# A change to a kernel

A Trainium2 kernel in raw Bass for eight cores. Each change is traced through the code before it is run; then its result is given, and at the end why.

## The inputs

From the reference program:

~~~python
kernel_name = 'mk_recurrent_d2_jaxref_r8_a1a90c'
~~~

The reference program's inputs, by name, type and shape, before any split over the cores:

~~~text
L0_attn_x: float32 [4, 1024, 128]
L0_attn_g1: float32 [128]
L0_attn_b1: float32 [128]
L0_attn_Wqkv_a: float32 [128, 384]
L0_attn_bqkv_a: float32 [384]
L0_attn_Wp_a: float32 [128, 128]
L0_attn_bp_a: float32 [128]
L0_attn_Wqkv_s: float32 [128, 384]
L0_attn_bqkv_s: float32 [384]
L0_attn_Wo_s: float32 [128, 128]
L0_attn_bo_s: float32 [128]
L0_attn_Wo: float32 [128, 128]
L0_attn_bo: float32 [128]
L0_attn_gm: float32 [128]
L0_attn_bm: float32 [128]
L0_attn_W1: float32 [128, 512]
L0_attn_b1m: float32 [512]
L0_attn_W2: float32 [512, 128]
L0_attn_b2m: float32 [128]
L0_ffn_W_fc: float32 [512, 128]
L0_ffn_ln_w: float32 [512]
L0_ffn_ln_b: float32 [512]
L0_ffn_W_proj: float32 [128, 512]
L1_attn_wq: float32 [1024, 128]
L1_attn_wk: float32 [1024, 128]
L1_attn_wv: float32 [1024, 128]
L1_attn_wo: float32 [128, 1024]
L1_ffn_w_gate: float32 [352, 128]
L1_ffn_w_up: float32 [352, 128]
L1_ffn_w_down: float32 [128, 352]
~~~

## The kernel

This version passes the check below. Parts that the changes do not touch are left out, as marked.

~~~python
from contextlib import ExitStack
import numpy as np
import concourse.bass as bass
from concourse import mybir
F32 = mybir.dt.float32
F32R = mybir.dt.float32r
BF16 = mybir.dt.bfloat16
I32 = mybir.dt.int32
ALU = mybir.AluOpType
ACT = mybir.ActivationFunctionType
X = mybir.AxisListType.X
NB, L, C = 1, 1024, 128
NCORES, NSEQ = 8, 4
P = 128
T = L // P
H0, E0 = 16, 8
GH = 4
HH = 2 * GH
H1, E1 = 16, 64
FF, FB = 512, 4
# ... lines 21 to 26 left out
C_ID, C_KLE, C_JGT, C_BLK, C_CAUS, C_SELA, C_SELB, C_HM, C_HMS, C_H4, C_PICK = (
    0, 128, 256, 384, 512, 768, 896, 1024, 1032, 1040, 1044)
C_N = 1046
# ... lines 30 to 36 left out
JOBS = (
# ... lines 38 to 41 left out
    + [("xnT", "v", 1), ("v0", "v", 3), ("v1", "v", 2),
# ... lines 43 to 60 left out
    def __init__(self, sem, per_seq, before=0):
        self.sem, self.per_seq, self.before = sem, per_seq, before
# ... lines 63 to 109 left out
def program(nc, x, head_w, wv_t, wo_t, wtab, vtab, rtab, ctab, w_gate, w_up, w_down, out):
    with ExitStack() as ctx:
# ... lines 112 to 115 left out
        def sig(name, per_seq, before=0):
            return Signal(sem(name), per_seq, before)
        cst = sb("cst", [P, C_N])
        vec = sb("vec", [P, V_N])
        row = sb("row", [P, R_N])
        ident = cst[:, C_ID:C_ID + P]
        hmask = cst[:, C_HM:C_HM + HH]
        hmask_s = cst[:, C_HMS:C_HMS + HH]
        gmask = cst[:, C_H4:C_H4 + GH]
        ident_b = sb("ident_b", [P, P], BF16)
        causal_b = sb("causal_b", [P, 2 * P], BF16)
        sel = [cst[:, C_SELA:C_SELA + P], cst[:, C_SELB:C_SELB + P]]
# ... lines 128 to 143 left out
        hst = sb("hst", [P, 5, T])
        xnT = sb("xnT", [P, L])
# ... lines 146 to 154 left out
        wstage = ((xn[:, :, :].rearrange("p t c -> p (t c)"), slice(0, T * C)), (wdn_rest[:, :], slice(T * C, WN)))
# ... lines 156 to 158 left out
        probs = sb("probs", [P, 12 * 512])
        quarter = [probs[:, k * 512:(k + 1) * 512].rearrange("p (j r) -> p j r", j=GH) for k in range(12)]
        am = quarter[0:8]
        pr = quarter[0:3]
        whole = quarter[3:9]
        sum_flat = sumT[:, :].rearrange("p (k j r) -> p k j r", k=2, j=GH)
        own_p = quarter[9:12] + [sum_flat[:, k, :, :] for k in range(2)]
        nmx = sb("nmx", [P, 4, GH])
# ... lines 167 to 179 left out
        qfm = [w[:, k * GH:(k + 1) * GH, :] for k in range(2) for w in (x1, s0, gate)]
        with ExitStack() as layer0:
# ... lines 182 to 184 left out
            wfc = wts[:, W_FC:W_FC + FF]
# ... lines 186 to 192 left out
            hid = big0[:, :].rearrange("p (t n) -> p t n", t=T)
# ... lines 194 to 196 left out
            rdenT, qf, kf, z0, z1, z2, z3, zfree, ktok_, state_ = (work[:, k * L:(k + 1) * L] for k in range(10))
# ... lines 198 to 205 left out
            own_p = own_p + [linT[:, 0:GH * P].rearrange("p (j r) -> p j r", j=GH)]
# ... lines 207 to 237 left out
        def bank(n):
            return pair[n // 2][:, n % 2, :]
        def jflat(name):
            where = JOBS[JOB[name]][2]
            return bank(int(where[1])) if isinstance(where, str) else flat(where)
# ... lines 243 to 250 left out
        tern_ready = sem("ternary_ready")
# ... lines 252 to 273 left out
        win_exp = sig("win_exp", 32)
        win_tr = sig("win_tr", 32)
        win_w = sig("win_probsT", 32)
        win_own = sig("win_own_masked", 32)
# ... lines 278 to 288 left out
        qfm_ready = sig("qfm_ready", T)
        win_pv = sig("win_pv", T)
        win_whole_used = sig("win_probsT_used", T)
        win_out = sig("win_out", T)
        lin_a = sig("lin_a", 32)
        lin_am = sig("lin_masked_by_vector", 24)
        lin_raw = sig("lin_copied", T)
        lin_own = sig("lin_masked_by_gpsimd", T)
        lin_padded = sig("lin_values_padded", T)
        lin_pv = sig("lin_pv", T)
# ... lines 299 to 302 left out
        rdl_full = sig("lin_rden_transposed", 2)
        rdl_out = sig("lin_rdenT_ready", 2)
        lin_out = sig("lin_out", T)
        fc_full = sig("fc_filled", T)
        fc_gelu = sig("fc_gelu", T)
# ... lines 308 to 352 left out
        def drained(eng, b, name):
            k = JOB[name]
            eng.wait_ge(*(by_v if JOBS[k][1] == "v" else by_a)(b, drained_count(k)))
        def pad_window(ap, h):
            at = 24 + 32 * h - 8 * (h % GH)
# ... lines 358 to 363 left out
        def ring_bank(*use):
            return bank(RING_BANKS[RING_AT[use] % 3])
# ... lines 366 to 391 left out
        def _(sp):
# ... lines 393 to 400 left out
            drained(sp, 0, "QT3")
            sp.dma_start(hw[:, :, :, :], head_w).then_inc(hw_in, 16)
            sp.wait_ge(xb_ready.sem, 1)
            drained(sp, 0, "xnT")
# ... lines 405 to 413 left out
        def _(pool):
# ... lines 415 to 426 left out
            def rstd_half(k, a):
                at = slice(4 * a, 4 * a + 4)
# ... lines 429 to 436 left out
            for k, w in enumerate((W_FC, W_PROJ)):
# ... lines 438 to 442 left out
                pool.tensor_tensor(m, above, below, ALU.subtract).then_inc(tern_ready, 1)
            for b in range(NB):
                pool.wait_ge(row_in, 16)
                drained(pool, b, "xaT")
                pool.tensor_tensor(xa[:, :, :], xn[:, :, :], row[:, R_BO:R_BO + C].unsqueeze(1)
                                   .broadcast_to([P, T, C]), ALU.add).then_inc(xb_ready.sem, 1)
                def mask_queries(n):
                    if n == 0:
                        pool.wait_ge(*feat(b, 2))
                    if n >= 6:
                        pool.wait_ge(*lin_a(b, 4 * (n - 5)))
                    pool.tensor_tensor(qfm[n % 6], qf[:, n * P:(n + 1) * P].unsqueeze(1).broadcast_to([P, GH, P]),
                                       gmask.unsqueeze(2).broadcast_to([P, GH, P]), ALU.mult)\
                        .then_inc(qfm_ready.sem, 1)
                def pad_values(n):
                    if n == 0:
                        drained(pool, b, "v1")
                    if n >= 2:
                        pool.wait_ge(*win_pv(b, n - 1))
# ... lines 462 to 466 left out
                def win_mask(u):
                    pool.wait_ge(*win_w(b, u + 1))
                    if u == 0:
                        pool.wait_ge(tern_ready, 2)
                    if u >= 6:
                        pool.wait_ge(*win_pv(b, (u - 6) // 4 + 1))
                    pool.tensor_tensor(own_p[u % 6], whole[u % 6],
                                       cst[:, C_KLE:C_KLE + P].unsqueeze(1).broadcast_to([P, GH, P]), ALU.mult)\
                        .then_inc(win_own.sem, 1)
# ... lines 476 to 483 left out
                def lin_values(n):
                    if n < 5:
                        pool.wait_ge(*win_pv(b, T - 1 if n < 2 else T))
                    else:
                        pool.wait_ge(*lin_pv(b, n - 4))
                    pool.tensor_copy(pad_heads(lin_pad[n % 5]), val[:, n, C:2 * C].rearrange("p (h e) -> p h e", e=E0))\
                        .then_inc(lin_padded.sem, 1)
                def lin_mask(n):
                    pool.wait_ge(*lin_raw(b, n + 1))
                    to = am[(4 * n + 3) % 8]
                    pool.tensor_tensor(to, to, cst[:, C_KLE:C_KLE + P].unsqueeze(1).broadcast_to([P, GH, P]), ALU.mult)\
                        .then_inc(lin_own.sem, 1)
                pad_values(0)
                for n in range(T):
# ... lines 498 to 505 left out
                    elif n == 6:
# ... lines 507 to 514 left out
                for n in range(T):
# ... lines 516 to 522 left out
                    if n == 5:
                        rstd(b, 2, hst[:, 4, :], hst[:, 3, :])
                for a in range(2):
                    rstd_half(3 + a, a)
                pick = [cst[:, C_PICK + k:C_PICK + k + 1] for k in range(2)]
# ... lines 528 to 538 left out
                def fp4_step(part, n):
# ... lines 540 to 549 left out
                    elif n == 1:
                        flink(pool.tensor_tensor(b3(fs_), b3(fs_), scale(0), ALU.mult))
                    elif n == 2:
                        flink(pool.tensor_scalar(fy_, fa_, 0.25, None, ALU.is_gt))
                    elif n < FP4_STEPS - 1:
# ... lines 555 to 557 left out
                        elif op == "add":
                            flink(pool.tensor_tensor(fz0[:, 0:size], fz0[:, 0:size], fz1[:, 0:size], ALU.add))
                        elif op == "sum":
                            flink(pool.tensor_tensor(fy_, fy_, fz0[:, 0:size], ALU.add))
                        elif op == "step":
# ... lines 563 to 582 left out
        def _(act):
            act.dma_start(vec[:, :], vtab).then_inc(vec_in, 16)
            act.dma_start(cst[:, :], ctab).then_inc(cst_in, 16)
# ... lines 586 to 589 left out
            for dst, src, n in ((ident_b, C_ID, P), (causal_b, C_CAUS, 2 * P)):
                act.activation(dst[:, :], cst[:, src:src + n], ACT.Copy).then_inc(set_a, 1)
# ... lines 592 to 594 left out
            for k, reps_of in enumerate(((0, 1), (2, 3), (0, 2), (1, 3))):
                to = pick_rep[:, k, :, :].rearrange("p t (g r e) -> p t g r e", r=4, e=E0)
                for rep in reps_of:
                    act.activation(to[:, :, :, rep, :], id4, ACT.Copy).then_inc(reps, 1)
            for k, w in enumerate((W_FC, W_PROJ)):
                act.activation(gate[:, 4 * k:4 * k + 4, :].rearrange("p t c -> p (t c)"), wts[:, w:w + FF], ACT.Abs,
                               accum_out=rsum[:, k:k + 1]).then_inc(abs_sums, 1)
            act.wait_ge(set_v, 5)
            for b in range(NB):
# ... lines 604 to 610 left out
                    act.activation(neg_part[:, :], jflat(job), ACT.Relu, bias=minus_bias, scale=-scale)\
                       .then_inc(feat_neg.sem, 1)
                    act.activation(pos_part[:, :], jflat(job), ACT.Relu, bias=bias, scale=scale).then_inc(by_a.sem, 1)
                    act.wait_ge(*feat_neg(b, 1 if job == "ks" else 2))
                    act.activation(neg_part[:, :], neg_part[:, :], ACT.Exp, scale=-1.0).then_inc(feat_exp.sem, 1)
                def split_hi_part(name, hi, bias):
                    full(name)
                    act.activation(hi[:, :], jflat(name), ACT.Identity, bias=bias).then_inc(split_hi.sem, 1)
                def copy_rep(name, dst):
                    full(name)
                    act.activation(dst[:, :], jflat(name), ACT.Copy).then_inc(by_a.sem, 1)
                split_hi_part("ka", ka_hi, vec[:, V_BKA:V_BKA + 1])
                split_hi_part("qa", qa_hi, bqa_s[:, 0:1])
                features("ks", z2, z3, vec[:, V_BKS:V_BKS + 1], bks_neg[:, 0:1], 1.0)
                copy_rep("KT0", KT[0])
                copy_rep("KT2", KT[2])
                features("qs", z0, z1, bqs_s[:, 0:1], bqs_neg[:, 0:1], WIN_SCALE)
                copy_rep("QT0", QT[0])
                copy_rep("QT2", QT[2])
                def win_whole(u):
                    act.wait_ge(*win_tr(b, u + 1))
                    if u >= 6:
                        act.wait_ge(*win_whole_used(b, (u - 6) // 4 + 1))
                        act.wait_ge(*win_own(b, u - 5))
                    act.activation(whole[u % 6].rearrange("p j r -> p (j r)"), bank(6), ACT.Copy).then_inc(win_w.sem, 1)
                def win_exps(u):
                    act.wait_ge(*win_max(b, u + 1))
                    if u >= 3:
                        act.wait_ge(*win_tr(b, u - 2))
                    S = pair[u % 3][:, :, :].rearrange("p a n -> p (a n)").rearrange("p (j k) -> p j k", j=GH)
                    for j in range(GH):
                        ins = act.activation(pr[u % 3][:, j, :], S[:, j, P:2 * P], ACT.Exp, bias=nmx[:, u % 4, j:j + 1])
                    ins.then_inc(win_exp.sem, 1)
                win_exps(0)
                win_exps(1)
                for n in range(T):
                    for k in range(4):
                        win_whole(4 * n + k)
                        if 4 * n + 2 + k < 4 * T:
                            win_exps(4 * n + 2 + k)
                    if n in (1, 2):
# ... lines 652 to 666 stand in the diff
                    ins = act.activation(h_sq[t], hid[:, t, :], ACT.Square, bias=hst[:, 1, t:t + 1],
                                         accum_out=hst[:, 2, t:t + 1])
                    if t == T - 1:
                        ins.then_inc(hid_sq.sem, 1)
                def hidden_norm(t):
                    act.activation(hid[:, t, :], hid[:, t, :], ACT.Identity, bias=hst[:, 0, t:t + 1],
                                   scale=hst[:, 4, t:t + 1]).then_inc(hid_norm_a.sem, 1)
                def drain_sumT(a):
# ... lines 675 to 686 stand in the diff
                            hidden_squares(t)
                    if n == 6:
                        act.wait_ge(*hid_shift(b, 1))
                        hidden_norm(0)
                    if n == 7:
                        drain_sumT(0)
                        for t in range(1, 4):
                            hidden_norm(t)
                def drain_fT(f, a):
                    full(f"fT_{f}{a}")
                    act.activation(hidT[:, f, a * 512:(a + 1) * 512], jflat(f"fT_{f}{a}"), ACT.Identity,
                                   bias=vec[:, V_LNB + f:V_LNB + f + 1],
                                   scale=vec[:, V_LNW + f:V_LNW + f + 1]).then_inc(by_a.sem, 1)
                def ln_squares(k, src):
                    act.wait_ge(*ln_mean(b, k + 1))
                    for t in range(4 * (k % 2), 4 * (k % 2) + 4):
                        ins = act.activation(tmp[:, t, :], src[:, t, :], ACT.Square, bias=st[:, 1, t:t + 1],
                                             accum_out=st[:, 6, t:t + 1])
                    ins.then_inc(ln_sq.sem, 1)
                drain_sumT(1)
                ln_squares(0, s0)
                for f in range(FB):
                    drain_fT(f, 0)
                ln_squares(1, s0)
                for f in range(FB):
                    drain_fT(f, 1)
                act.wait_ge(wstage_in, 16 * 6)
                for dst, func in ((fa, ACT.Abs), (fs, ACT.Sign)):
                    for src, at in wstage:
                        ins = act.activation(dst[:, at], src, func)
                    ins.then_inc(fp4_abs, 1)
                for a in range(2):
                    full(f"ffn{a}")
                    act.activation(gate[:, 4 * a:4 * a + 4, :], jtiles(f"ffn{a}"), ACT.Silu).then_inc(by_a.sem, 1)
                for a in range(2):
                    full(f"hT{a}")
                    act.activation(xaT[:, a * 512:(a + 1) * 512], jflat(f"hT{a}"), ACT.Identity,
                                   bias=vec[:, V_BM:V_BM + 1], scale=vec[:, V_GM:V_GM + 1]).then_inc(by_a.sem, 1)
                for a in range(2):
                    for f in range(FB):
                        full(f"w1_{f}{a}")
                        act.activation(h1T[:, f, a * 512:(a + 1) * 512], jflat(f"w1_{f}{a}"), ACT.Gelu,
                                       bias=vec[:, V_B1M + f:V_B1M + f + 1]).then_inc(by_a.sem, 1)
                def weights_part(n):
                    act.wait_ge(g_full, n + 1)
                    act.activation(wqkT[:, n // 2, 4 * (n % 2):4 * (n % 2) + 4, :].rearrange("p h c -> p (h c)"),
                                   bank((1, 2, 6, 7)[n]), ACT.Copy).then_inc(g_ready, 1)
                def drain_x1T(a):
                    full(f"x1T{a}")
                    act.activation(xnT[:, a * 512:(a + 1) * 512], jflat(f"x1T{a}"), ACT.Copy).then_inc(by_a.sem, 1)
# ... lines 737 to 745 left out
                act.activation(xqT, bank(6), ACT.Copy).then_inc(xq_ready, 1)
                def k_hi_part(i, a):
                    act.wait_ge(k_full, k_count(i, a))
                    act.activation(kT_hi[i % 2][:, a * 512:(a + 1) * 512], ring_bank("k", i, a), ACT.Copy)\
                       .then_inc(k_hi, 1)
                def q_hi_part(i):
                    act.wait_ge(q_full, i + 1)
                    act.activation(qT_hi[i % 2][:, :], ring_bank("q", i), ACT.Copy, scale=L1_SCALE).then_inc(q_hi, 1)
                def exp(i, n, h):
                    j = SLOTS[n]
                    act.wait_ge(s_max, (i * TQ + n) * 2 + h + 1)
                    act.activation(pb[2 * (i % 2) + h][:, P_AT[j]:P_AT[j] + WIDTH[j]], scores_of(j, h), ACT.Exp,
                                   bias=nm1[:, i % 2, h, j:j + 1], accum_out=dn1[:, i % 2, h, j:j + 1]).then_inc(s_exp, 1)
                def pt_part(p, g):
# ... lines 760 to 763 left out
                    act.activation(pt[n % NPT][0], ring_bank("t", p, g, 0), ACT.Copy).then_inc(t_a, 1)
                def v_part(m):
                    act.wait_ge(v_full, m + 1)
                    act.activation(vall[m // T][:, m % T, :, :].rearrange("p h e -> p (h e)"), ring_bank("v", m), ACT.Copy)\
                       .then_inc(v_by_a, 1)
                def rdenT_part(p):
# ... lines 770 to 772 left out
                    act.activation(rdT, ring_bank("rd", p), ACT.Copy).then_inc(rT_ready, 1)
# ... lines 774 to 783 left out
                def ffn_part(name):
# ... lines 785 to 788 left out
                    if name == "xqT":
                        act.activation(xaT[:, 0:TQ * P], src, ACT.Copy).then_inc(x_by_a, 1)
                    elif name[0] == "w":
                        k = int(name[1])
                        n = min(P, FI - k * P)
                        for a in range(2):
                            act.activation(wgT[:, a, k * P:k * P + n], src[:, a * P:a * P + n], ACT.Copy)
                        act.activation(wdT[0:n, k, :], src[0:n, 2 * P:3 * P], ACT.Copy).then_inc(x_by_a, 1)
                    elif name == "down":
                        act.activation(gate[:, 0:TQ, :], src.rearrange("p (t c) -> p t c", t=TQ), ACT.Silu).then_inc(x_by_a, 1)
                    elif name[0] == "g":
# ... lines 800 to 802 left out
                    else:
                        k = int(name[3])
                        n = min(P, FI - k * P)
                        act.activation(hqT[k][0:n, :], src[0:n, :], ACT.Copy).then_inc(x_by_a, 1)
# ... lines 807 to 857 left out
        def _(dve):
# ... lines 859 to 861 left out
            def bcm(ap, n):
                return ap.unsqueeze(1).broadcast_to([P, n, ap.shape[1]])
# ... lines 864 to 918 left out
            slink(dve.tensor_scalar(half[:, 0:2], bank(7)[:, 0:2], 1.0 / (FF * C), 1e-6, ALU.mult, ALU.add))
# ... lines 920 to 923 left out
            for b in range(NB):
# ... lines 925 to 940 left out
                    dve.scalar_tensor_tensor(ff[:, :], ee[:, :], 0.0001, pos_part[:, :], ALU.add, ALU.add)\
                       .then_inc(feat.sem, 1)
                split_lo_part(1, "ka", ka_lo, ka_hi, vec[:, V_BKA:V_BKA + 1])
                split_lo_part(2, "qa", qa_lo, qa_hi, bqa_s[:, 0:1])
                copy_rep("KT1", KT[1])
                copy_rep("KT3", KT[3])
                feature(1, z3, z2, kf)
                copy_rep("QT1", QT[1])
                copy_rep("QT3", QT[3])
                full("xnT")
                dve.tensor_copy(xnT[:, :], jflat("xnT")).then_inc(by_v.sem, 1)
                feature(2, z1, z0, qf)
                dve.wait_ge(row_in, 16)
                for k in range(2):
                    full(f"v{k}")
                    dve.tensor_tensor(val[:, 4 * k:4 * k + 4, :],
                                      jflat(f"v{k}").rearrange("p (t n) -> p t n", n=2 * C),
                                      bcm(row[:, R_BV:R_BV + 2 * C], 4), ALU.add).then_inc(by_v.sem, 1)
                def win_merge(u):
                    dve.wait_ge(*win_scores(b, u + 1))
                    S = pair[u % 3][:, :, :].rearrange("p a n -> p (a n)").rearrange("p (j k) -> p j k", j=GH)
                    before = S[:, :, 0:P] if u >= 4 else bcm(neg[:, :], GH)
                    own[0] += 1
                    dve.copy_predicated(S[:, :, P:2 * P], bcm(cst[:, C_JGT:C_JGT + P].bitcast(I32), GH), before)\
                       .then_inc(v_own, 1)
                    return own[0]
                def win_maxima(u, merged):
                    dve.wait_ge(v_own, setup_steps + merged)
                    S = pair[u % 3][:, :, :].rearrange("p a n -> p (a n)").rearrange("p (j k) -> p j k", j=GH)
                    dve.tensor_reduce(nmx[:, u % 4, :], S[:, :, P:2 * P], X, ALU.max, negate=True)\
                       .then_inc(win_max.sem, 1)
                def win_norm(n):
                    dve.wait_ge(*win_pv(b, n + 1))
                    link(dve.reciprocal(rden_w[:, :], bank(7)[:, P:2 * P]))
                    dve.tensor_tensor(winT[:, n * P:(n + 1) * P], bank(7)[:, 0:P], rden_w[:, :], ALU.mult)\
                       .then_inc(win_out.sem, 1)
                def kv_evac(k):
                    dve.wait_ge(*kv_full(b, k + 1))
                    m = 4 - k
                    dve.tensor_tensor(tmp[:, 4 * k:4 * k + m, :], bank(6)[:, 0:m * P].rearrange("p (t c) -> p t c", t=m),
# ... lines 981 to 991 stand in the diff
                        dve.tensor_tensor_scan(z0[:, :], kf[:, :], kf[:, :], 0.0, ALU.add, ALU.bypass)\
                           .then_inc(scan_out.sem, 1)
                    if n in (3, 4):
                        kv_evac(n - 3)
                    if n == 5:
                        dve.wait_ge(*den_full(b, 1))
# ... lines 998 to 1011 stand in the diff
                    if n == 0:
# ... lines 1013 to 1019 stand in the diff
                        lin_norm(n - 1)
                    if n == 2:
                        dve.wait_ge(wstage_in, 16 * 6)
                        fp4_scales(link, 0, xn[:, :, :], wdn_rest[:, :].unsqueeze(1))
                    if 1 <= n < 5:
                        at = slice(2 * n - 2, 2 * n)
                        dve.wait_ge(*fc_gelu(b, 2 * n))
                        dve.tensor_scalar(hst[:, 1, at], hst[:, 0, at], -1.0 / FF, None, ALU.mult)\
                           .then_inc(hid_mean.sem, 1)
                    if n == 5:
                        dve.wait_ge(*hid_sq(b, 1))
                        dve.tensor_scalar(hst[:, 3, :], hst[:, 2, :], 1.0 / FF, LN_EPS, ALU.mult, ALU.add)\
                           .then_inc(stat_in.sem, 1)
                    if n == 6:
                        dve.wait_ge(*rstd_out(b, 3))
                        dve.tensor_tensor(hst[:, 0, :], hst[:, 1, :], hst[:, 4, :], ALU.mult).then_inc(hid_shift.sem, 1)
                def half_of(a):
                    return slice(4 * a, 4 * a + 4)
                def ln_mean_part(src, a):
                    at = half_of(a)
                    link(dve.tensor_reduce(st[:, 0, at], src[:, at, :], X, ALU.add))
                    dve.tensor_scalar(st[:, 1, at], st[:, 0, at], -1.0 / C, None, ALU.mult).then_inc(ln_mean.sem, 1)
                def ln_var_part(k, a):
                    at = half_of(a)
                    dve.wait_ge(*ln_sq(b, k + 1))
                    dve.tensor_scalar(st[:, 2, at], st[:, 6, at], 1.0 / C, LN_EPS, ALU.mult, ALU.add)\
                       .then_inc(stat_in.sem, 1)
                def ln_norm_part(k, dst, src, a):
                    dve.wait_ge(*rstd_out(b, 4 + k))
                    for t in range(4 * a, 4 * a + 4):
                        ins = dve.tensor_scalar(dst[:, t, :], src[:, t, :], st[:, 1, t:t + 1], st[:, 3, t:t + 1],
                                                ALU.add, ALU.mult)
                    ins.then_inc(xn_ready.sem, 1)
                def mixed_part(a):
                    at = half_of(a)
                    full(f"mixed{a}")
                    dve.tensor_tensor(s0[:, at, :], jtiles(f"mixed{a}"), xa[:, at, :], ALU.add).then_inc(by_v.sem, 1)
                    drained(dve, b, f"mixed{a}")
                    ln_mean_part(s0, a)
                def gated_part(a):
                    at = half_of(a)
                    drained(dve, b, f"ffn{a}")
                    link(dve.tensor_tensor(tmp[:, at, :], s0[:, at, :], gate[:, at, :], ALU.mult))
                    link(dve.tensor_tensor(s0[:, at, :], tmp[:, at, :], xs[:, at, :], ALU.add))
                def mlp_part(a):
# ... lines 1065 to 1067 left out
                    drained(dve, b, f"mlp{a}")
                    link(dve.tensor_tensor(x1[:, at, :], tmp[:, at, :], s0[:, at, :], ALU.add))
                    ln_mean_part(x1, a)
                for t in range(4, T):
                    dve.tensor_scalar(hid[:, t, :], hid[:, t, :], hst[:, 1, t:t + 1], hst[:, 4, t:t + 1],
# ... lines 1073 to 1081 left out
                link(dve.tensor_tensor(s0[:, :, :], s0[:, :, :], bcm(row[:, R_B2:R_B2 + C], T), ALU.add))
# ... lines 1083 to 1091 left out
                def k_lo_part(i, a):
                    dve.wait_ge(k_hi, k_count(i, a))
                    at = slice(a * 512, (a + 1) * 512)
# ... lines 1095 to 1117 left out
                def out_part(p):
# ... lines 1119 to 1122 left out
                    dve.tensor_tensor(oT[p % 4], bank(6), rdT, ALU.mult).then_inc(o_ready, 1)
# ... lines 1124 to 1199 left out
        def _(pe):
            def mm(o, lhsT, rhs, start=True, stop=True, **kw):
                return pe.matmul(o, lhsT, rhs, start=start, stop=stop, **kw)
# ... lines 1203 to 1205 left out
            mm(bank(7)[:, 0:2], ones[:, :], rsum[:, :]).then_inc(set_pe, 1)
            for b in range(NB):
                def begin(name):
                    for k in before_on_banks(JOB[name]):
                        drained(pe, b, JOBS[k][0])
# ... lines 1211 to 1217 left out
                def wide(name, lhsT, rhs):
                    begin(name)
                    for a in range(2):
                        ins = mm(jflat(name)[:, a * 512:(a + 1) * 512], lhsT, rhs[:, a * 512:(a + 1) * 512])
# ... lines 1222 to 1224 left out
                drained(pe, b, "xaT")
                pe.wait_ge(qkv_in, 16)
                def replicate(name, t, k, hi, lo):
                    begin(name)
                    for a in range(2):
                        at = slice(a * 512, (a + 1) * 512)
                        mm(jflat(name)[:, at], pick_rep[:, k, t, :], hi[:, at], stop=False)
                        ins = mm(jflat(name)[:, at], pick_rep[:, k + 1, t, :], lo[:, at], start=False)
# ... lines 1233 to 1237 left out
                wide("ks", wts[:, W_QKVS + C:W_QKVS + 2 * C], xaT)
                pe.wait_ge(reps, 8)
                drained(pe, b, "ka")
                for t in range(4):
                    replicate(f"KT{t}", t, 2, ka_hi, ka_lo)
                wide("qs", wts[:, W_QKVS:W_QKVS + C], xaT)
                drained(pe, b, "qa")
                for t in range(4):
                    replicate(f"QT{t}", t, 0, qa_hi, qa_lo)
                transpose_tiles("xnT", xn)
                for k in range(2):
                    begin(f"v{k}")
                    for t in range(4 * k, 4 * k + 4):
                        for a, w in enumerate((W_QKVA, W_QKVS)):
                            at = (t % 4) * 2 * C + a * C
                            ins = mm(jflat(f"v{k}")[:, at:at + C], xaT[:, t * P:(t + 1) * P],
                                     wts[:, w + 2 * C:w + 3 * C])
                    end(ins)
                def win_qk(u):
                    n, g = u // 4, u % 4
                    if u < 3:
                        drained(pe, b, ("QT3", "xnT", "v1")[u])
                        if u == 0:
                            drained(pe, b, "QT2")
                    else:
                        pe.wait_ge(*win_exp(b, u - 2))
                    S = pair[u % 3][:, :, :].rearrange("p a n -> p (a n)").rearrange("p (j k) -> p j k", j=GH)
                    lo = (n - 1) * P if n else 0
                    rows = slice(32 * g, 32 * g + 32)
                    for j in range(GH):
                        ins = mm(S[:, j, (0 if n else P):2 * P], QT[j][rows, n * P:(n + 1) * P], KT[j][rows, lo:(n + 1) * P])
                    ins.then_inc(win_scores.sem, 1)
                def win_transpose(u):
                    pe.wait_ge(*win_exp(b, u + 1))
                    n = u // 4
                    if u == 0:
                        drained(pe, b, "v0")
                    elif u % 4 == 0 and n in (2, 3):
                        pe.wait_ge(*ktok_out(b, n - 1))
                    elif u % 4 == 0 and n in (4, 5):
# ... lines 1278 to 1285 stand in the diff
                        ins = pe.transpose(bank(6)[:, j * P:(j + 1) * P], pr[u % 3][:, j, :], ident)
                    ins.then_inc(win_tr.sem, 1)
                def win_sum(n, at, values, probs_of, first, last):
                    for j in range(GH):
                        for g in range(4):
                            ins = mm(bank(7)[32 * g:32 * g + 32, at:at + P], values(GH * g + j),
                                     probs_of[(4 * n + g) % 6][:, j, :], start=first and j == 0,
                                     stop=last and j == GH - 1, skip_group_check=True)
                    return ins
                def win_before(n):
                    pe.wait_ge(*win_w(b, 4 * n + 4))
                    pe.wait_ge(*v_padded(b, 2 * n + 1))
                    if n:
                        pe.wait_ge(*win_out(b, n))
                        win_sum(n, 0, lambda h: pad_window(v_pad[:, (n - 1) % 3, :], h), whole, True, False)
                def win_weights(n):
                    win_sum(n, P, lambda h: ones_pad[:, 24 - 8 * (h % GH):56 - 8 * (h % GH)], whole, n == 0, False)\
                        .then_inc(win_whole_used.sem, 1)
                def win_own_values(n):
                    pe.wait_ge(*win_own(b, 4 * n + 4))
# ... lines 1306 to 1321 stand in the diff
                        pe.wait_ge(*feat(b, 1))
                        for t in range(4 * (n - 1), 4 * n):
                            ins = pe.transpose(bank(6)[:, t % 4 * P:(t % 4 + 1) * P], kf[:, t * P:(t + 1) * P], ident)
                        ins.then_inc(ktok_full.sem, 1)
                    else:
                        pe.wait_ge(*ktok_out(b, 2))
# ... lines 1328 to 1333 stand in the diff
                    if n < T:
                        win_qk(4 * n + 2)
                        win_qk(4 * n + 3)
                        win_transpose(4 * n)
                    if n:
                        win_before(n - 1)
                    if n < T:
                        win_transpose(4 * n + 1)
                    if n + 1 < T:
                        win_qk(4 * n + 4)
                    if n:
                        win_weights(n - 1)
                    if n < T:
                        win_transpose(4 * n + 2)
                    if n + 1 < T:
                        win_qk(4 * n + 5)
                    if n:
# ... lines 1351 to 1370 stand in the diff
                        pe.wait_ge(*rdl_out(b, 2))
                    elif n == 1:
                        pe.wait_ge(*win_out(b, T))
                    else:
                        pe.wait_ge(*lin_out(b, n - 1))
                    if n:
                        pe.wait_ge(*state_step(b, n))
                        mm(o[:, 0:P], state[:, n, :], qf[:, n * P:(n + 1) * P], stop=False, skip_group_check=True)
                    pe.wait_ge(*lin_padded(b, n + 1))
                    pe.wait_ge(*lin_am(b, 3 * n + 3))
                    pe.wait_ge(*lin_own(b, n + 1))
                    for j in range(GH):
                        for g in range(4):
                            ins = mm(o[32 * g:32 * g + 32, 0:P], pad_window(lin_pad[n % 5], GH * g + j),
# ... lines 1385 to 1397 stand in the diff
                    at = slice(a * 512, (a + 1) * 512)
# ... lines 1399 to 1408 stand in the diff
                        pe.wait_ge(*fc_gelu(b, T))
                        projected(0)
                def mixed(a):
                    begin(f"mixed{a}")
                    drained(pe, b, f"sumT{a}")
                    for t in range(4 * a, 4 * a + 4):
                        ins = mm(jtiles(f"mixed{a}")[:, t % 4, :], sumT[:, t * P:(t + 1) * P], wts[:, W_O:W_O + C])
                    end(ins)
                def transpose_hidden(f, a):
                    begin(f"fT_{f}{a}")
                    pe.wait_ge(*(hid_norm_v if a else hid_norm_a)(b, 4))
                    for t in range(4 * a, 4 * a + 4):
                        ins = pe.transpose(jtiles(f"fT_{f}{a}")[:, t % 4, :], hid[:, t, f * P:(f + 1) * P], ident)
                    end(ins)
                def hidden_out(a):
                    begin(f"ffn{a}")
                    drained(pe, b, f"fT_3{a}")
                    for t in range(4 * a, 4 * a + 4):
                        for f in range(FB):
                            ins = mm(jtiles(f"ffn{a}")[:, t % 4, :], hidT[:, f, t * P:(t + 1) * P], wproj[:, f, :],
                                     start=(f == 0), stop=(f == FB - 1))
                    end(ins)
                def transpose_half(name, a, src, normed):
                    begin(f"{name}{a}")
                    pe.wait_ge(*xn_ready(b, normed))
                    for t in range(4 * a, 4 * a + 4):
                        ins = pe.transpose(jtiles(f"{name}{a}")[:, t % 4, :], src[:, t, :], ident)
                    end(ins)
                def mlp_in(f, a):
                    begin(f"w1_{f}{a}")
                    drained(pe, b, f"hT{a}")
                    end(mm(jflat(f"w1_{f}{a}"), wts[:, W_1 + f * P:W_1 + (f + 1) * P], xaT[:, a * 512:(a + 1) * 512]))
                def mlp_out(a):
                    begin(f"mlp{a}")
                    drained(pe, b, f"w1_3{a}")
                    for t in range(4 * a, 4 * a + 4):
                        for f in range(FB):
                            ins = mm(jtiles(f"mlp{a}")[:, t % 4, :], h1T[:, f, t * P:(t + 1) * P],
                                     wts[:, W_2 + f * P:W_2 + (f + 1) * P], start=(f == 0), stop=(f == FB - 1))
                    end(ins)
                mixed(0)
# ... lines 1450 to 1467 left out
                for n, at in enumerate((1, 2, 6, 7)):
                    for k in range(4):
                        at_p = 4 * (n % 2) + k
                        ins = pe.transpose(bank(at)[:, k * P:(k + 1) * P], hw[:, at_p, n // 2, :], ident)
                    ins.then_inc(g_full, 1)
                def take(*use):
                    at = RING_AT[use]
                    if at < 3:
                        drained(pe, b, f"x1T{min(at, 1)}")
# ... lines 1477 to 1480 left out
                def proj_k(i, a):
                    mm(take("k", i, a), wqkT[:, 1, i, :], xnT[:, a * 512:(a + 1) * 512]).then_inc(k_full, 1)
                def proj_q(i):
                    mm(take("q", i), wqkT[:, 0, i, :], xqT).then_inc(q_full, 1)
                def scores(i, *slots):
                    k = i % 2
                    for n in slots:
# ... lines 1488 to 1496 left out
                        y = slice(j * P, (j + 1) * P)
                        for at in range(0, w, 512):
                            to = min(w, at + 512)
                            for m, (q_part, k_part) in enumerate(((qT_hi, kT_hi), (qT_hi, kT_lo), (qT_lo, kT_hi))):
                                for h in range(2):
                                    rows = slice(E1 * h, E1 * h + E1)
                                    mm(scores_of(j, h)[:, at:to], q_part[k][rows, y], k_part[k][rows, at:to],
                                       start=(m == 0), stop=(m == 2), skip_group_check=True)
                        for h in range(2):
                            mm(scores_of(j, h)[:, w - 2 * P:w], ident_b[:, :], causal_b[:, :], start=False,
                               skip_group_check=True).then_inc(s_full, 1)
                def project_v(m):
# ... lines 1509 to 1511 left out
                    for k in range(2):
                        ins = mm(o[:, k * 256:(k + 1) * 256], xnT[:, t * P:(t + 1) * P],
# ... lines 1514 to 1532 left out
                def pv(p, g):
# ... lines 1534 to 1541 left out
                    for k, (kb, j0) in enumerate(GROUPS[g]):
                        to = at + (TQ - j0) * P
                        for h in range(2):
                            ins = mm(bank(6)[E1 * h:E1 * h + E1, j0 * P:TQ * P],
# ... lines 1546 to 1549 left out
                def project_out(half, *pairs):
                    o = ring_bank("out", half)
                    for p in pairs:
                        pe.wait_ge(o_ready, p + 1)
                        for t in range(TQ):
                            ins = mm(o[:, t * C:(t + 1) * C], oT[p % 4][:, t * P:(t + 1) * P], wo[:, p, :],
# ... lines 1556 to 1558 left out
                def ffn(name):
                    o = take("x", name)
                    if name == "down":
                        pe.wait_ge(x_by_a, X_BY_A.index("hqT2") + 1)
                        for t in range(TQ):
                            for k in range(3):
                                n = min(P, FI - k * P)
                                ins = mm(o[:, t * C:(t + 1) * C], hqT[k][0:n, t * P:(t + 1) * P], wdT[0:n, k, :],
                                         start=(k == 0), stop=(k == 2))
                    elif name == "xqT":
# ... lines 1569 to 1571 left out
                    elif name[0] == "w":
# ... lines 1573 to 1578 left out
                    elif name[0] in "gu":
# ... lines 1580 to 1582 left out
                        ins = mm(o[:, 0:FI], xaT[:, t * P:(t + 1) * P], wgT[:, "gu".index(name[0]), :])
# ... lines 1584 to 1590 left out
                def select_queries(*slots):
                    for j in slots:
                        for k in range(2):
                            ins = mm(bank(6)[:, j * P:(j + 1) * P], xn[:, 2 * j + k, :], sel[k], start=(k == 0), stop=(k == 1))
# ... lines 1595 to 1662 left out
def kernel(**inputs):
# ... lines 1664 to 1681 left out
    def ctab(half):
        first, second = one * (half == 0), one * (half == 1)
        tri, full = (f > p) * np.float32(NEG), np.full((P, P), np.float32(NEG))
        return np.concatenate([
# ... lines 1686 to 1689 left out
            (p % 32 // E0 == f[:, 0:GH]) * one, np.full((P, 1), first), np.full((P, 1), second)],
# ... lines 1691 to 1705 left out
~~~

## The check

Each version is built for the chip and then run in the instruction-level simulator with its race detector on. The run must end, and the outputs must be finite and agree with the reference within bounds. A version can fail by a data race, a semaphore race, a deadlock, NaN or inf, wrong values, a read of memory that it has not written, or a refusal by the build. The simulator fills memory that was never written with NaN and refuses most reads of bytes that still belong to an earlier tile. The race detector takes semaphore waits and drains, with what follows from them, as order. Queue order serves between TensorE's matmuls and transposes, except in the row-tile case below; on another engine it does not order a compute instruction's write after an earlier compute instruction's read, whatever the distance. It also counts as data races, when nothing orders them, two engines on one PSUM bank and 32-partition quadrant, reads included; two matmuls from different row tiles of one tiling mode into one bank and quadrant; and two Pool instructions in which different Q7 cores both read or both write the same 16 partitions, the cores being counted from each operand's start partition. A wait on an engine's compute instruction covers its earlier compute instructions. Most reads of SBUF or PSUM bytes last written under another tensor's name are refused, padding included.

## Change 1, to the kernel above

~~~diff
--- before.py
+++ after.py
@@ -652,15 +652,16 @@
                         act.wait_ge(*ktok_full(b, n))
                         act.activation(ktok[:, 4 * (n - 1):4 * n, :], bank(6).rearrange("p (t c) -> p t c", t=4), ACT.Copy)\
                            .then_inc(ktok_out.sem, 1)
-                    if n in (6, 7):
-                        act.wait_ge(*rdl_full(b, n - 5))
-                        act.activation(rdenT[:, (n - 6) * 512:(n - 5) * 512], bank(6), ACT.Copy).then_inc(rdl_out.sem, 1)
+                def lin_rden(k):
+                    act.wait_ge(*rdl_full(b, k + 1))
+                    act.activation(rdenT[:, k * 512:(k + 1) * 512], bank(6), ACT.Copy).then_inc(rdl_out.sem, 1)
+                lin_rden(0)
                 def lin_copy(n):
                     act.wait_ge(*lin_a(b, 4 * n + 4))
                     if n >= 2:
                         act.wait_ge(*lin_pv(b, n - 1))
                     elif n == 0:
-                        act.wait_ge(*win_pv(b, T))
+                        act.wait_ge(*win_whole_used(b, T))
                     act.activation(am[(4 * n + 3) % 8].rearrange("p j r -> p (j r)"), bank(3), ACT.Copy)\
                        .then_inc(lin_raw.sem, 1)
                 def hidden_squares(t):
@@ -675,12 +676,19 @@
                     full(f"sumT{a}")
                     act.activation(sumT[:, a * 512:(a + 1) * 512], jflat(f"sumT{a}"), ACT.Identity, bias=bsum[:, 0:1])\
                        .then_inc(by_a.sem, 1)
+                def hidden_gelu(t):
+                    act.wait_ge(*fc_full(b, t + 1))
+                    act.activation(hid[:, t, :], bank(4 + t % 2), ACT.Gelu, accum_out=hst[:, 0, t:t + 1])\
+                       .then_inc(fc_gelu.sem, 1)
+                hidden_gelu(0)
+                hidden_gelu(1)
                 for n in range(T):
                     lin_copy(n)
-                    for t in range(2 * n, min(2 * n + 2, T)):
-                        act.wait_ge(*fc_full(b, t + 1))
-                        act.activation(hid[:, t, :], bank(4 + t % 2), ACT.Gelu, accum_out=hst[:, 0, t:t + 1])\
-                           .then_inc(fc_gelu.sem, 1)
+                    if n == 0:
+                        lin_rden(1)
+                    if 1 <= n < 4:
+                        hidden_gelu(2 * n)
+                        hidden_gelu(2 * n + 1)
                     if 1 <= n < 5:
                         act.wait_ge(*hid_mean(b, n))
                         for t in range(2 * n - 2, 2 * n):
@@ -981,11 +989,24 @@
                                       bcm(cst[:, C_BLK:C_BLK + P], m), ALU.mult).then_inc(kv_out.sem, 1)
                 def win_rows(u):
                     win_maxima(u, win_merge(u))
+                def lin_evac(n, g):
+                    dve.wait_ge(*lin_a(b, 4 * n + g + 1))
+                    if n >= 2:
+                        dve.wait_ge(*lin_pv(b, n - 1))
+                    elif n:
+                        dve.wait_ge(*win_whole_used(b, T))
+                    else:
+                        dve.wait_ge(*win_tr(b, 4 * T))
+                    dve.tensor_tensor(am[(4 * n + g) % 8], bank(g).rearrange("p (j r) -> p j r", j=GH),
+                                      bcm(cst[:, C_KLE:C_KLE + P], GH), ALU.mult).then_inc(lin_am.sem, 1)
                 win_rows(0)
                 win_rows(1)
                 for n in range(T + 1):
                     for u in range(4 * n + 2, min(4 * n + 6, 4 * T)):
                         win_rows(u)
+                    if n == T:
+                        for g in range(3):
+                            lin_evac(0, g)
                     if n:
                         win_norm(n - 1)
                     if n == 3:
@@ -998,14 +1019,6 @@
                         dve.tensor_scalar(z1[:, 0:P], bank(6)[:, 0:P], 1e-6, None, ALU.add).then_inc(den_out.sem, 1)
                         dve.wait_ge(*den_out(b, 1))
                         dve.reciprocal(z1[:, P:2 * P], z1[:, 0:P]).then_inc(den_rec.sem, 1)
-                def lin_evac(n, g):
-                    dve.wait_ge(*lin_a(b, 4 * n + g + 1))
-                    if n >= 2:
-                        dve.wait_ge(*lin_pv(b, n - 1))
-                    elif n == 0:
-                        dve.wait_ge(*win_pv(b, T))
-                    dve.tensor_tensor(am[(4 * n + g) % 8], bank(g).rearrange("p (j r) -> p j r", j=GH),
-                                      bcm(cst[:, C_KLE:C_KLE + P], GH), ALU.mult).then_inc(lin_am.sem, 1)
                 def lin_norm(n):
                     at = slice(n * P, (n + 1) * P)
                     dve.wait_ge(*lin_pv(b, n + 1))
@@ -1013,7 +1026,7 @@
                         dve.wait_ge(*rdl_out(b, 2))
                     dve.tensor_tensor(linT[:, at], bank(6 + n % 2)[:, 0:P], rdenT[:, at], ALU.mult).then_inc(lin_out.sem, 1)
                 for n in range(T + 1):
-                    if n < T:
+                    if 1 <= n < T:
                         for g in range(3):
                             lin_evac(n, g)
                     if n:
@@ -1278,8 +1291,6 @@
                         pe.wait_ge(*kv_out(b, n - 3))
                     elif u % 4 == 0 and n == 6:
                         pe.wait_ge(*den_out(b, 1))
-                    elif u % 4 == 0 and n == 7:
-                        pe.wait_ge(*rdl_out(b, 1))
                     else:
                         pe.wait_ge(*win_w(b, u))
                     for j in range(GH):
@@ -1306,16 +1317,16 @@
                     v = vd_pad[:, n % 2, :] if n else v_pad[:, 0, :]
                     win_sum(n, 0, lambda h: pad_window(v, h), own_p, False, True).then_inc(win_pv.sem, 1)
                 def key_products(n):
-                    pe.wait_ge(*win_w(b, 4 * n + 4))
+                    pe.wait_ge(*(rdl_out(b, 1) if n == T else win_w(b, 4 * n + 4)))
                     if n == 5:
                         pe.wait_ge(*den_in(b, 1))
                         heads = cst[:, C_BLK:C_BLK + P].rearrange("p (h e) -> p h e", e=E0)[:, :, 0]
                         for t in range(T):
                             ins = mm(bank(6)[:, t * H0:(t + 1) * H0], z2[:, t * P:(t + 1) * P], heads)
                         ins.then_inc(den_full.sem, 1)
-                    elif n in (6, 7):
+                    elif n in (7, 8):
                         pe.wait_ge(*den_wide(b, 1))
-                        for t in range(4 * (n - 6), 4 * (n - 5)):
+                        for t in range(4 * (n - 7), 4 * (n - 6)):
                             ins = pe.transpose(bank(6)[:, t % 4 * P:(t % 4 + 1) * P], z3[:, t * P:(t + 1) * P], ident)
                         ins.then_inc(rdl_full.sem, 1)
                     elif n in (1, 2):
@@ -1328,6 +1339,25 @@
                         for t in range(4 * (n - 3), min(T - 1, 4 * (n - 2))):
                             ins = mm(bank(6)[:, t % 4 * P:(t % 4 + 1) * P], ktok[:, t, :], val[:, t, C:2 * C])
                         ins.then_inc(kv_full.sem, 1)
+                def lin_products(n):
+                    pe.wait_ge(*qfm_ready(b, n + 1))
+                    if n == 0:
+                        pe.wait_ge(*win_exp(b, 4 * T))
+                    for g in range(4):
+                        if n and g < 3:
+                            pe.wait_ge(*lin_am(b, 3 * (n - 1) + g + 1))
+                        elif n:
+                            pe.wait_ge(*lin_raw(b, n))
+                        rows = slice(32 * g, 32 * g + 32)
+                        mm(bank(g), kf[rows, n * P:(n + 1) * P],
+                           qfm[n % 6][rows, :, :].rearrange("p j r -> p (j r)")).then_inc(lin_a.sem, 1)
+                def hidden(t):
+                    if t >= 2:
+                        pe.wait_ge(*fc_gelu(b, t - 1))
+                    elif t == 0:
+                        pe.wait_ge(tern_ready, 2)
+                        drained(pe, b, "xnT")
+                    mm(bank(4 + t % 2), xnT[:, t * P:(t + 1) * P], wfc).then_inc(fc_full.sem, 1)
                 win_qk(0)
                 win_qk(1)
                 for n in range(T + 1):
@@ -1351,20 +1381,13 @@
                         win_own_values(n - 1)
                     if n < T:
                         win_transpose(4 * n + 3)
-                    if 1 <= n < T:
+                    if n in (1, 2, 3, 4, 5, 7):
                         key_products(n)
-                def lin_products(n):
-                    pe.wait_ge(*qfm_ready(b, n + 1))
-                    if n == 0:
-                        pe.wait_ge(*win_exp(b, 4 * T))
-                    for g in range(4):
-                        if n and g < 3:
-                            pe.wait_ge(*lin_am(b, 3 * (n - 1) + g + 1))
-                        elif n:
-                            pe.wait_ge(*lin_raw(b, n))
-                        rows = slice(32 * g, 32 * g + 32)
-                        mm(bank(g), kf[rows, n * P:(n + 1) * P],
-                           qfm[n % 6][rows, :, :].rearrange("p j r -> p (j r)")).then_inc(lin_a.sem, 1)
+                    if n == T - 1:
+                        hidden(0)
+                        hidden(1)
+                        lin_products(0)
+                key_products(T)
                 def lin_values(n):
                     o = bank(6 + n % 2)
                     if n == 0:
@@ -1385,13 +1408,6 @@
                                      am[(4 * n + g) % 8][:, j, :], start=(n == 0 and j == 0), stop=(j == GH - 1),
                                      skip_group_check=True)
                     ins.then_inc(lin_pv.sem, 1)
-                def hidden(t):
-                    if t >= 2:
-                        pe.wait_ge(*fc_gelu(b, t - 1))
-                    elif t == 0:
-                        pe.wait_ge(tern_ready, 2)
-                        drained(pe, b, "xnT")
-                    mm(bank(4 + t % 2), xnT[:, t * P:(t + 1) * P], wfc).then_inc(fc_full.sem, 1)
                 def projected(a):
                     begin(f"sumT{a}")
                     pe.wait_ge(*lin_out(b, 4 * a + 4))
@@ -1399,10 +1415,11 @@
                     mm(jflat(f"sumT{a}"), wts[:, W_PA:W_PA + C], winT[:, at], stop=False)
                     end(mm(jflat(f"sumT{a}"), wts[:, W_OS:W_OS + C], linT[:, at], start=False))
                 for n in range(T + 1):
-                    if n < T:
+                    if 1 <= n < T:
                         lin_products(n)
                     for t in range(2 * n, min(2 * n + 2, T)):
-                        hidden(t)
+                        if n:
+                            hidden(t)
                     if n:
                         lin_values(n - 1)
                     if n == 6:
~~~

### Trace

1. Hunks in order.
 - ACT: the `rdl_full`/`rdl_out` drain of bank 6 into `rdenT` leaves the window loop and becomes `lin_rden(k)`, with `lin_rden(0)` straight after the loop. `lin_copy(0)` waits `win_whole_used(b, T)` instead of `win_pv(b, T)`.
 - ACT: `hidden_gelu(0)` and `hidden_gelu(1)` (banks 4, 5, buffer `hid`) go ahead of the linear loop; `lin_rden(1)` follows `lin_copy(0)`.
 - DVE: `lin_evac` moves up; its n = 0 trips run at window n = T before `win_norm(7)`, waiting `win_tr(b, 32)`; n = 1 waits `win_whole_used(b, T)`.
 - DVE: the old definition goes, and the later loop starts at n = 1.
 - PE: `win_transpose(28)` loses its `rdl_out(1)` wait; `key_products` for the denominators moves from n = 6, 7 to 7, 8.
 - PE: `hidden(0)`, `hidden(1)`, `lin_products(0)` run at the end of n = 7; `key_products(8)` comes after the loop.

2. Bank 6 and `rdenT`. `win_transpose(28)` now takes the else branch, `win_w(b, 28)`, the copy of trip 27 out of bank 6. `key_products(6)` no longer writes there, so nothing else occupies the bank. At n = 7, `key_products(7)` waits `win_w(b, 32)`, then `den_wide`, transposes `z3` tiles 0 to 3 and raises `rdl_full` to 1. ACT reaches `lin_rden(0)` after `win_whole(31)`. `key_products(8)` selects `rdl_out(b, 1)`, writes tiles 4 to 7 and raises `rdl_full` to 2; `lin_rden(1)` fills columns 512 to 1023. `lin_values(0)` waits `rdl_out(b, 2)` before it writes bank 6. The counts agree with `per_seq` 2.

3. Banks 4 and 5. `hidden(0)` and `hidden(1)` overwrite pair 2, last used by u = 29 (29 % 3 = 2). Is its reader finished? `win_transpose(29)` waited `win_exp(b, 30)`, and the exps follow DVE's maxima through `win_max`. Banks 0 to 3 belong to u = 30 (pair 0) and u = 31 (pair 1), and `lin_products(0)` waits `win_exp(b, 32)`. Its four row tiles each have their own bank, 0 to 3, so no two row tiles meet. This is ordered.

4. Deadlock. Could DVE's early `lin_evac(0, g)` hold up `win_norm(7)` for ever? It waits `lin_a` 1 to 3, issued by PE at n = 7. PE needs `win_w(32)`, `den_wide`, `qfm_ready(1)` and `win_exp(32)`, none of which needs `win_norm(7)`. Then PE at n = 8 needs `win_out(b, 7)`, from `win_norm(6)`, already issued earlier on DVE. ACT's `lin_copy(0)` waits `lin_a` 4 and `win_whole_used` 8, that is `win_weights(7)`, which PE reaches at n = 8. `key_products(8)` waits `rdl_out` 1, raised before `lin_copy(0)`. `lin_rden(1)` then gets its fill. No cycle is found in the printed lines.

5. Buffers of `lin_evac(0, g)`. `am = quarter[0:8]` and `pr = quarter[0:3]`: am[0], am[1], am[2] are the three `pr` slots. Their writers are the exps and their readers are the transposes of u = 29 to 31. `win_tr(b, 32)` covers the readers, and those transposes waited for the exps. This closes.

6. Buffers of `lin_evac(1, g)`: am[4], am[5], am[6] are quarters 4, 5, 6. Since `whole = quarter[3:9]`, they are whole[1], whole[2], whole[3], last filled at u = 31, 26, 27. PE's reads end with `win_whole_used(b, 8)`. Pool also reads them, in `win_mask(u)`: `own_p[u % 6], whole[u % 6]`. Does DVE know of `win_mask(31)`? `win_norm(7)` precedes on DVE and waits `win_pv(b, 8)`; `win_own_values(7)` waited `win_own(b, 32)` before that. Covered by DVE's own earlier wait.

7. Buffer of `lin_copy(0)`: `am[(4 * n + 3) % 8]` is am[3], quarter 3, which is whole[0]. Its last fill is u = 30 (30 % 6 = 0), and `win_mask(30)` on Pool reads it. The old wait, `win_pv(b, 8)`, implied `win_own(b, 32)` and so that read. The new wait is `win_whole_used(b, 8)`, raised by `win_weights(7)`. At n = 8, PE issues `win_before(7)`, `win_weights(7)`, then `win_own_values(7)`; the `win_own(b, 32)` wait stands in the last, after the increment.

8. Is there another path from `win_mask(30)`, the 31st `win_own`, to ACT?
 - ACT's own: `win_whole(31)` waits `win_own(b, 26)`; too small.
 - PE's before `win_weights(7)`: `win_own_values(6)` waited 28; too small.
 - `win_out(b, 7)` comes from `win_norm(6)`, after `win_pv(7)`, again 28.
 - `win_w(b, 32)` is ACT's own signal and says that whole[0] and whole[1] were filled, not that Pool has read them.
 - `den_wide`: in the old code PE waited for it at n = 6, before issuing `win_qk(30)`. Had a Pool signal of it stood behind `win_mask(30)`, the passing kernel would have locked. It gives no cover.
 - `v_padded(b, 15)`: the copy for n = 7 needs only `win_pv(6)`. `pad_values(0)` stands ahead of Pool's loop, which fits the next block being padded before that trip's masks, though the call lines are left out.
 - `qfm_ready(1)`, reached through `lin_a(4)`: `mask_queries(0)` depends on `feat(b, 2)`, an early signal. Its call site is left out. Only a site after `win_mask(30)` would give an order, and the six-slot ring points to filling during the windows.
 - `fc_full` carries `tern_ready` and `xnT`, both old.
 On the printed lines no wait orders Pool's read of quarter 3 before ACT's write.

9. Can the two actually meet? Pool's mask is a two-input elementwise operation, which the Trainium skill on GPSIMD puts at about twice VectorE's time, and Pool starts `win_mask(30)` only after ACT fills whole[0]. PE's `win_weights(7)` does not depend on Pool's last masks, so ACT may pass early. A late Pool read would pick up linear scores; the detector needs only the missing order.

10. Remaining places. `hidden_gelu(0)` writes `hid`, a view of `big0`, now before `win_pv(8)`. All score matmuls have finished by then, through `rdl_full`; whether another live tensor shares `big0` is in lines left out. `lin_a`, `lin_am` and `fc_gelu` are issued in their old orders, so their counts hold.

11. Forecast: the banks, counts and waits of the moved denominator and hidden work hold. The weakened wait of `lin_copy(0)` leaves Pool's `win_mask(30)` read of whole[0] unordered with ACT's write to am[3], the same bytes. A data race is expected first; the remaining doubt is the unseen placement of Pool's `mask_queries(0)` and `pad_values(7)`.

Verdict before the run: it fails with a data race (chance of passing: 17 in 100).

### Result

The version failed with a data race.

~~~text
RaceCondition: Single-core race (core 0)
WRITE(probs) without proper synchronization with prior op READ(probs) which is Pool instruction #76, but this WRITE is only synchronized with Pool instructions through #72.
Prior Instruction I-221 :  PL TensorTensor wait:S[win_pv]>=7 out=[dt.float32@probs_set+4608:[[6144, 128], [1, 512]]] in=[dt.float32@probs_set+1536:[[6144, 128], [1, 512]], dt.float32@cst_set+128:[[1046, 128], [0, 4], [1, 128]]] op=AluOpType.mult  update:S[win_own_masked]++1
Current Instruction I-810 : ACT Activation wait:S[win_probsT_used]>=8 out=[dt.float32@probs_set+1536:[[6144, 128], [1, 512]]] in=[dt.float32@pair1_set+512:[[1024, 128], [1, 512]], 0, 1, 0] func=ActivationFunctionType.Copy  update:S[lin_copied]++1
~~~

## Trying a fix

Step 7 found it: I-221 is `win_mask(30)` (`win_pv` >= 7, input offset 1536, quarter 3), and I-810 is `lin_copy(0)` writing those bytes after only `win_probsT_used` >= 8. ACT must also wait for `win_own` 32, which serves `lin_copy(1)` on quarter 7 too.

~~~diff
--- before.py
+++ after.py
@@ -663,4 +663,5 @@
                     elif n == 0:
                         act.wait_ge(*win_whole_used(b, T))
+                        act.wait_ge(*win_own(b, 4 * T))
                     act.activation(am[(4 * n + 3) % 8].rearrange("p j r -> p (j r)"), bank(3), ACT.Copy)\
                        .then_inc(lin_raw.sem, 1)
~~~

With `win_own` at 32, all Pool masks have finished reading `whole`, while `win_whole_used` still covers the reads by PE. The masks of trips 30 and 31 need `win_w` and `win_pv` 7, never `lin_copy(0)`, so no cycle appears. `lin_evac(1, g)` stays covered by `win_norm(7)`. The remaining risk is a second fault behind the first: `hidden_gelu(0)` writes `hid` before `win_pv(b, 8)`, and what else shares `big0` is not printed. Chance of passing: 83 in 100.

The patched version passed the check.

The run confirms the repair in the simulator; it was not run on a chip. The patch cures the fault. Count 31 would cover `win_mask(30)`, so 32 orders one mask more than quarter 3 needs. `lin_copy(1)` did not need the new wait: its `lin_a` 8 comes from `lin_products(1)`, which PE issues after the `win_own` 32 wait of `win_own_values(7)`. The copy gives up its overlap with Pool's last masks, but not with the sums of `win_own_values(7)`. "After only `win_probsT_used` >= 8" is false: `lin_copy(0)` also waits `lin_a` 4. No other printed place needs mending.

## Why change 1 failed

The Trainium skill's overview says that engines run in parallel unless a semaphore orders them, so a compute instruction's write needs a wait that covers each earlier reader on another engine. Before the change, `win_pv(b, T)` covered PE's reads of `whole` and Pool's last masks at once. A chip would be exposed too: if ACT arrives before Pool's read ends, the mask takes linear scores as window probabilities. How often that happens is not run.

The trace in hindsight. The forecast was right, by the true cause, and steps 7 and 8 decide it. Recounted: 30 % 6 = 0; (30 - 6) // 4 + 1 = 7; `win_whole(31)` waits `win_own` 26; `win_own_values(6)` waits 28.

Step 8 rested in part on left-out call sites for `mask_queries(0)` and `pad_values(7)`; the message settles that neither ordered this read, since ACT was synchronized with Pool only through #72, against #76. Step 10's doubt about `big0` was on left-out lines; the patched version leaves those lines alone and passes, which settles it for the simulator only.

To carry over. When a wait is moved to an earlier signal so that a buffer may be rewritten sooner, list every engine that reads the buffer and check that the new signal, or another wait before the write, covers each one's last read.
